# A change to a kernel

A Trainium2 kernel in raw Bass. Each change is traced through the code before it is run; then its result is given, and at the end why.

## The inputs

The reference program's inputs, by name, type and shape:

~~~text
L0_attn_x: float32 [8, 512, 128]
L0_attn_ln_gamma: float32 [128]
L0_attn_ln_beta: float32 [128]
L0_attn_W_in: float32 [128, 512]
L0_attn_conv_w: float32 [256, 1, 4]
L0_attn_conv_b: float32 [256]
L0_attn_A_log: float32 [16]
L0_attn_B_mat: float32 [16, 256]
L0_attn_C_mat: float32 [256, 16]
L0_attn_D_vec: float32 [256]
L0_attn_Wd: float32 [256, 256]
L0_attn_bd: float32 [256]
L0_attn_W_out: float32 [256, 128]
L0_ffn_router_w: float32 [128, 8]
L0_ffn_router_b: float32 [8]
L0_ffn_expert_w: float32 [8, 128, 128]
L0_ffn_expert_b: float32 [8, 128]
L1_attn_w_Q: float32 [128, 128]
L1_attn_w_K: float32 [128, 128]
L1_attn_w_V: float32 [128, 128]
L1_ffn_ew: float32 [6, 3]
L1_ffn_act_w: float32 [6]
L1_ffn_We: float32 [20, 128, 128]
L1_ffn_be: float32 [20, 128]
L1_ffn_Wq: float32 [6, 128, 128]
L1_ffn_Wk: float32 [6, 128, 128]
L1_ffn_Wv: float32 [6, 128, 128]
L1_ffn_Wo: float32 [6, 128, 128]
L1_ffn_ln_g: float32 [128]
L1_ffn_ln_b: float32 [128]
~~~

## The kernel

This version passes the check below. Parts that the changes do not touch are left out, as marked.

~~~python
from contextlib import ExitStack
import concourse.bass as bass
from concourse import mybir
F32 = mybir.dt.float32
F32R = mybir.dt.float32r
ACT = mybir.ActivationFunctionType
ALU = mybir.AluOpType
AX = mybir.AxisListType
P = 128
NB = 8
L = 512
D = 128
NT = L // P
# ... lines 14 to 23 left out
RING = 4
# ... lines 25 to 28 left out
HALF = P // 2
PAIRS = HU // 2
# ... lines 31 to 34 left out
def need(e, sem, value):
    if isinstance(value, int) and value <= 0:
        return
    e.wait_ge(sem, value)
def build(nc, a):
# ... lines 40 to 45 left out
    with ExitStack() as ctx:
        def sb(name, shape, dt=F32):
            return ctx.enter_context(nc.sbuf_tensor(name, shape, dt))
        def sem(name):
            return ctx.enter_context(nc.semaphore(name))
        bank_x = ctx.enter_context(nc.psum_tensor("bank_x", [P, 2, 1024], F32))
        bank_s = ctx.enter_context(nc.psum_tensor("bank_s", [P, 2, 512], F32))
        bank_o = ctx.enter_context(nc.psum_tensor("bank_o", [P, 512], F32))
        bank_m = ctx.enter_context(nc.psum_tensor("bank_m", [P, 512], F32))
        arena = -(-nc.sbuf_base // 32) * 32
        big = sb("big", [P, 30 * 1024])
        qst = nc.alloc_sbuf_tensor_at("qst", [P, RING, PAIRS, L], F32R, offset=arena)
        kst = nc.alloc_sbuf_tensor_at("kst", [P, RING, PAIRS, L], F32R, offset=arena + RING * PAIRS * L * 4)
        ident = sb("ident", [P, P])
        half = sb("half", [P, NT])
        eps_ln, eps_node = sb("eps_ln", [P, NT]), sb("eps_node", [P, NT])
        cv = sb("cv", [P, NH, KC + 4])
        cvh = sb("cvh", [P, NH, KC + 1])
        gb = sb("gb", [P, 2])
        alog = sb("alog", [P, 1])
        aneg = sb("aneg", [P, 2])
        w_in = sb("w_in", [P, 2 * DI])
        wd = sb("wd", [P, NH, DI])
        w_out = sb("w_out", [P, NH, D])
        woh = sb("woh", [P, NH, D])
        bmt = sb("bmt", [P, NH, NS])
        cmt = sb("cmt", [NS, DI])
        mean_w = sb("mean_w", [P, NS])
        rw = sb("rw", [P, NE])
        rb = sb("rb", [P, NE])
        rank = sb("rank", [P, NE])
        xw = sb("xw", [P, NE * D])
        xb = sb("xb", [NE, D])
        wc = sb("wc", [P, 3, P])
        lngb = sb("lngb", [P, 2, D])
# ... lines 81 to 84 left out
        at = sb("at", [P, 15 * 1024])
# ... lines 86 to 92 left out
        q_sb = [cut(L) for _ in range(RING)]
# ... lines 94 to 97 left out
        assert o[0] <= 15 * 1024, o
        atb = big[:, 24576:30720]
        o2 = [0]
        def cut2(n):
            o2[0] += n
            return atb[:, o2[0] - n:o2[0]]
        vaug = [at[:, o_ * 1024:(o_ + 1) * 1024].rearrange("p (c h m) -> p c h m", c=NT, h=HU) for o_ in (10, 11)]
        assert NT * HU * COL == 1024 and max(o[0], NODES * (PKC + WN + 1)) <= 10 * 1024
        ctx_sb = cut2(L)
        ctxT = cut2(L)
# ... lines 108 to 117 stand in the diff
        rs = cut2(NT)
        rs0 = cut2(NT)
        mv2 = cut2(NT * 2).rearrange("p (t s) -> p t s", t=NT)
        rs2, rs20 = cut2(NT), cut2(NT)
        stt2 = cut2(NT * 6).rearrange("p (t s) -> p t s", t=NT)
        nT, zn = cut2(L), cut2(L)
        assert o2[0] <= 6144, o2
        w0 = [0]
        def cutw(n):
            w0[0] += n
# ... lines 128 to 168 left out
        S = {}
# ... lines 170 to 172 left out
        def before(e, name, b, n=1):
# ... lines 174 to 187 left out
        names("f_", "x3_in", "tT_ps", "tT_ev", "mv", "rs", "rs_link", "nm", "z", "mv2", "rs2", "rs2_link", "y", "out", "link", "link2", "plink")
# ... lines 189 to 195 left out
        QC, QU = UC // RING, U // RING
        U_LAST = (NODES - 1) * NB
        kc, kn = Kind(), Kind()
        kc.node, kc.hd, kc.terms, kc.loads_qk, kc.loads_v = False, 8, TERMS_8, 1, 1
        kn.node, kn.hd, kn.terms, kn.loads_qk, kn.loads_v = True, 16, TERMS_16, 3, 2
        for c in (kc, kn):
            c.R = len(c.terms) * c.hd
            c.RS = max(c.R, 48)
            c.RM = c.RS + 2
            c.np_ = HU * c.hd
            c.scale = float(c.hd) ** -0.5
        def at_(c, q, r):
            x = Kind()
            x.q, x.r = q + r // RING, r % RING
            x.u = RING * x.q + x.r
            if isinstance(q, int):
                if not 0 <= x.u < U:
                    return None
                c = kc if x.u < UC else kn
            x.c, x.un = c, x.u - UC
            x.b = 2 * x.q + x.r // 2
            x.half = x.r % 2
            x.turn = x.q - QC * c.node
            return x
        def only(x, node):
            return x if x is not None and x.c.node == node else None
        def units(e, body):
            for q in range(QU):
                for r in range(RING):
                    body(None, q, r)
        def final(x):
            if x is None or not isinstance(x.un, int) or x.un < U_LAST:
                return None
            return x.un - U_LAST
        def stacked(x):
            n = 16 * 4 * len(x.c.terms) * (x.turn + 1)
            return n + 16 * 4 * len(kc.terms) * QC if x.c.node else n
# ... lines 233 to 241 left out
        def tile_of(n):
            return n // 2 % GH ^ 1, 2 * (n // 8) + n % 2
        def paced(x, node, first):
            return node if x.c.node else first
# ... lines 246 to 249 left out
        class Slots:
            def __init__(self):
                self.n, self.readers = 0, [None, None]
            def take(self, sem_=None, value=None):
                s_ = self.n % 2
                self.n += 1
                before_, self.readers[s_] = self.readers[s_], (sem_, value)
                return bank_x[:, s_, :], before_
        def staged(e, body, depth):
            for b in range(depth - 1):
                body(b)
            with e.Fori(depth - 1, NB) as it:
# ... lines 262 to 267 stand in the diff
        def _(sp):
            first_weights = ((cv[:, :, :], a["cv"]), (gb[:, :], a["gb"]), (w_in[:, :], a["w_in"]), (wd[:, :, :], a["wd"]),
                             (bmt[:, :, :], a["bmt"]), (w_out[:, :, :], a["w_out"]), (alog[:, :], a["alog"]))
            other_weights = ((cmt[:, :], a["cmt"]), (rw[:, :], a["rw"]), (rb[:, :], a["rb"]), (xw[:, :], a["xw"]), (xb[:, :], a["xb"]),
                             (wc[:, 0:2, :], a["wckq"]), (wc[:, 2, :], a["wcv"]), (lngb[:, 0, :], a["lng"]), (lngb[:, 1, :], a["lnb"]))
            assert (len(first_weights), len(other_weights)) == (N_W, N_W2)
            def weights(group, done):
                for dst, src in group:
                    sp.dma_start(dst, src).then_inc(done, 16)
            def row(t, i):
                return t[bass.ds(i, 1)].rearrange("o p n -> (o p) n")
            def when(*waits):
                for x, v in waits:
                    need(sp, x, v)
                    if not isinstance(v, int):
# ... lines 283 to 285 left out
            def body(b):
                if batch(b):
                    when((S["a_hn"], b + 1))
                    sp.dma_start(xt, tokens(a["x"], b)).then_inc(S["a_x"], 16)
                if isinstance(b, int) and b == 0:
                    weights(first_weights, s_w)
                if isinstance(b, int) and b == 1:
                    weights(other_weights, s_w2)
                    sp.dma_start(pk_sb, a["pk"].rearrange("c p n -> p c n")).then_inc(S["p_in"], 16)
                b = b - 3
                if batch(b):
                    when((S["a_mb_ev"], b + 2))
                    for t, first in ((0, COL), (1, 0)):
                        sp.dma_start(dB_d[bass.ds(b, 1)][:, :, t, :].rearrange("o n l -> (o n) l"),
                                     dbx[first:first + NS, :]).then_inc(S["a_dB_out"], 16)
            staged(sp, body, 4)
# ... lines 302 to 306 left out
            def load_qk(x):
                if x is None:
                    return
                t, done = st_qk[x.half], S[f"c_qk{x.half}"]
                when((S["c_kh_ps"], x.u - 1), *[(S["c_qh_ps"], x.un - 1)] * x.c.node)
                if x.c.node:
                    when((S["c_store"], 16 * (x.un + 1)))
                    sp.dma_start(t[:, 0:WA], row(w_d, x.un // NB)[:, 0:WA]).then_inc(done, 16)
                    sp.dma_start(t[:, WA:WA + L], row(nodes_d, x.un)).then_inc(done, 16)
                    sp.dma_start(t[:, WA + L:WA + 2 * L], row(nodes_d, (x.un // 40) * NB + x.un % NB)).then_inc(done, 16)
                else:
                    sp.dma_start(t[:, WA:WA + L], row(x2T_d, x.u // 2)).then_inc(done, 16)
            def load_v(x):
                if x is None:
                    return
                t, done = st_v[x.half], S[f"c_v{x.half}"]
                when((S["c_v_ev"], x.u - 1))
                if x.c.node:
                    when((S["c_store"], 16 * (x.un + 1)))
                    sp.dma_start(t[:, 0:P], row(w_d, x.un // NB)[:, WA:WA + P]).then_inc(done, 16)
                    sp.dma_start(t[:, P:P + L], row(nodes_d, ((x.un // NB + 1) // 2) * NB + x.un % NB)).then_inc(done, 16)
                else:
                    sp.dma_start(t[:, P:P + L], row(x2T_d, x.u // 2)).then_inc(done, 16)
# ... lines 330 to 332 left out
                    return
                when((S["c_wo_ev"], x.un - 1))
                sp.dma_start(st_o[x.half], row(w_d, x.un // NB)[:, WA + P:WN]).then_inc(S[f"c_o{x.half}"], 16)
            def rows_m(x, k):
                if x is None:
                    return
                when((S["c_mT_ev"], 2 * x.u + k + 1))
                for f in range(2):
                    sp.dma_start(qst[f * HALF + x.c.RS:f * HALF + x.c.RM, x.r, GH // 2 * k:GH // 2 * (k + 1), :].bitcast(F32),
                                 mT[16 * f:16 * (f + 1), :].bitcast(F32)).then_inc(S["c_m_dma"], 16)
# ... lines 343 to 348 stand in the diff
                when((S["c_ex"], 16 * (x.u - RING + 1)), (S["c_sp"], 2 * x.u + 1))
                def rows(to, of, i, part):
                    for f in range(2):
                        first = f * HALF + i * x.c.hd
                        sp.dma_start(to[first:first + x.c.hd, x.r, :, :].bitcast(F32),
                                     of[f * n // 2:(f + 1) * n // 2, part, :].bitcast(F32)).then_inc(done, 16)
                for i, (_, part) in enumerate(x.c.terms):
                    rows(kst, k_parts, i, part)
                if between is not None:
                    rows_m(*between)
                when((S["c_sp"], 2 * x.u + 2))
                for i, (part, _) in enumerate(x.c.terms):
                    rows(qst, q_parts, i, part)
# ... lines 362 to 390 left out
                when((S["f_y"], j + 1))
                sp.dma_start(tokens(a["out"], j), x3s.rearrange("p (t d) -> p t d", t=NT)).then_inc(S["f_out"], 16)
            def body(b):
                b0, b2 = b - 1, b - 3
                if batch(b0):
                    when((S["b_mv"], b0 + 1))
                    sp.dma_start(xt, tokens(a["x"], b0)).then_inc(S["b_x"], 16)
                if batch(b):
                    when((S["b_c_ps"], 2 * b + 1))
                    sp.dma_start(hsb, row(hs_d, b)).then_inc(S["b_hs"], 16)
# ... lines 401 to 430 stand in the diff
                load_x2(at_(c, q, r))
                store(at_(c, q, r - 1))
                load_o(at_(c, q, r + 1))
                load_x3(at_(c, q, r - 1))
                store_out(at_(c, q, r - 2))
                ahead, nxt = at_(c, q, r + 3), at_(c, q, r + 1)
                rows_m(nxt, 0)
                if ahead is None:
                    rows_m(nxt, 1)
                else:
                    stack(ahead, (nxt, 1))
                store_x3(at_(c, q, r - 1))
            units(sp, body)
            load_x3(at_(kn, QU - 1, RING - 1))
            for r in (RING - 2, RING - 1):
# ... lines 446 to 450 left out
        def _(pool):
# ... lines 452 to 478 left out
            def split(x):
                if x is None:
                    return
                base = UC + 2 * x.un if x.c.node else x.u
                before_ = at_(x.c, x.q, x.r - 1)
                if before_ is not None:
                    need(pool, S[f"c_stk{before_.r}"], stacked(before_))
                need(pool, S["c_kf_ev"], x.u + 1)
                pool.sem_inc(passed, 1)
                in_parts(kf, kp_, base, S["c_sp"], 1 if x.c.node else 2)
                if x.c.node:
                    need(pool, S["c_qf_ev"], x.un + 1)
                    pool.sem_inc(passed, 1)
                    in_parts(qf, qp, base + 1, S["c_sp"], 1)
            def residual_rstd(x):
                x = only(x, False)
                if x is None or not x.half:
                    return
                rstd(mv, rs0, rs, eps_ln[:, :], (S["c_mv"], x.b + 1), (S["c_plink"], x.b + 1), S["c_rs"])
            def body(b):
                b2 = b - 2
                if batch(b2):
# ... lines 501 to 521 stand in the diff
                j = final(x)
                if j is None:
                    return
                rstd(mv, rs0, rs, eps_node[:, :], (S["f_mv"], j + 1), (S["f_rs_link"], j + 1), S["f_rs"])
                need(pool, S["f_x3_in"], 16 * (j + 1))
                pool.tensor_tensor(x33, x33, b3, ALU.add).then_inc(S["f_plink"], 1)
                need(pool, S["f_nm"], j + 1)
                pool.tensor_tensor(z3, z3, g3, ALU.mult).then_inc(S["f_plink"], 1)
                need(pool, S["f_plink"], 2 * j + 2)
                pool.tensor_tensor(zn, zn, x2s, ALU.add).then_inc(S["f_z"], 1)
# ... lines 532 to 536 left out
            def body(c, q, r):
                residual_rstd(at_(c, q, r - 1))
                final_sum(at_(c, q, r - 1))
                split(at_(c, q, r + 3))
                final_rstd(at_(c, q, r - 1))
            units(pool, body)
            end = at_(kn, QU - 1, RING - 1)
# ... lines 544 to 546 left out
        def _(act):
# ... lines 548 to 552 left out
            def body(b):
                b0, b1, b2 = b, b - 1, b - 2
                if batch(b0):
                    now(act, "a_hT_ps", b0)
                    before(act, "a_win_ps", b0)
                    act.activation(hT, bank_m[:, :], ACT.Identity, bias=gb[:, 1:2], scale=gb[:, 0:1]).then_inc(S["a_hT_ev"], 1)
# ... lines 559 to 581 left out
            staged(act, body, 3)
# ... lines 583 to 586 left out
            def ev_qT(x):
# ... lines 588 to 591 left out
                need(act, S["c_wo_ev"], x.un - RING + 1)
                act.activation(q_sb[x.r], ring.take()[0][:, 0:L], ACT.Identity, bias=st_qk[x.half][:, 3 * P:3 * P + 1]).then_inc(S["c_q_ev"], 1)
            def ev_kh(x, src=None):
                if x is None:
                    return
                src = ring.take()[0][:, 0:L] if src is None else src
                need(act, S["c_kh_ps"], x.u + 1)
                if x.c.node:
                    need(act, S["c_sp"], 2 * x.u - 1)
                    act.activation(kf, src, ACT.Identity, bias=st_qk[x.half][:, 3 * P + 1:WA]).then_inc(S["c_kf_ev"], 1)
                else:
                    need(act, S["c_sp"], 2 * x.u)
                    act.activation(kf, src, ACT.Copy).then_inc(S["c_kf_ev"], 1)
# ... lines 605 to 611 left out
            def ev_v(x, src=None):
                if x is None:
                    return
                src = ring.take()[0] if src is None else src
                need(act, S["c_v_ps"], x.u + 1)
                need(act, S["c_pv_ps"], 4 * (x.u - 2) + 4)
                act.activation(vaug[x.half][:, :, :, 0:x.c.hd],
                               src[:, 0:NT * x.c.np_].rearrange("p (k h m) -> p k h m", k=NT, h=HU), ACT.Copy).then_inc(S["c_v_ev"], 1)
            def ev_m(x, k):
# ... lines 621 to 625 left out
                act.activation(mT[0:32, :], bank_m[0:32, 0:P], ACT.Copy).then_inc(S["c_mT_ev"], 1)
# ... lines 627 to 668 left out
            def body(b):
                b1, b2 = b - 1, b - 2
                if batch(b1):
                    now(act, "b_xT_ps", b1)
                    before(act, "b_e_ps", b1, NT)
                    act.activation(hT, bank_m[:, :], ACT.Copy).then_inc(S["b_xT_ev"], 1)
                if batch(b2):
                    scale(b2, NT - 1)
                if batch(b1):
# ... lines 678 to 681 left out
                                       accum_out=sm[:, t:t + 1]).then_inc(S["b_ex"], 1)
                    now(act, "b_mg", b1)
                    scale(b1, 0)
                    now(act, "b_mgT_ps", b1)
                    before(act, "b_yb_ps", b1)
                    act.activation(mgT, bank_m[0:NE, :], ACT.Copy).then_inc(S["b_mgT_ev"], 1)
                    scale(b1, 1)
                if batch(b2):
                    now(act, "b_x2T_ps", b2)
                    before(act, "b_outT", b2, 16)
# ... lines 692 to 704 stand in the diff
                    for i in range(8):
                        exp(x, k, i)
                        if i == paced(x, 1, 3):
                            ev_pv(*((last, 1) if k == 0 else (x, 0)))
                        if i == 1:
                            ev_m(*led_group(c, q, r, k))
                        if k == 0:
                            if i == paced(x, 2, 7):
                                ev_v(at_(c, q, r + 1))
                            if i == 6:
                                ev_cT(last)
                        else:
                            if i == 1:
                                ev_final(last)
                            if i == 2:
                                ev_qT(ahead)
                                ev_kh(only(ahead, False))
                            if i == 6:
                                ev_kh(only(ahead, True))
                            if i == 7:
                                ev_qh(ahead)
                                ev_x3T(last)
            units(act, body)
            end = at_(kn, QU - 1, RING - 1)
# ... lines 729 to 732 left out
        def _(pe):
# ... lines 734 to 736 left out
            def body(b):
                b0, b1, b2 = b, b - 1, b - 2
                if batch(b0):
                    now(pe, "a_hn", b0)
                    before(pe, "a_hT_ev", b0)
                    for t in range(NT):
                        mm = pe.transpose(bank_m[:, t * P:(t + 1) * P], hn[:, t * P:(t + 1) * P], ident[:, :])
# ... lines 744 to 757 left out
                if batch(b1):
                    now(pe, "a_xs", b1)
                    before(pe, "a_z_ev", b1, NH)
                    for h in range(NH):
                        for k in range(NH):
                            mm = pe.matmul(bank_s[:, h, :], wd[:, k, h * P:(h + 1) * P], xs_at(b1, k),
                                           start=(k == 0), stop=(k == NH - 1))
                    mm.then_inc(S["a_z_ps"], 1)
            staged(pe, body, 3)
# ... lines 767 to 770 left out
            for c in range(NODES):
                pe.matmul(bx0[:, c * P:(c + 1) * P], wv(c, "WeKT"), wv(c, "WkP"), start=True, stop=True)
                pe.matmul(bx1[:, c * P:(c + 1) * P], wv(c, "WeVT"), wv(c, "Wv"), start=True, stop=True)
                pe.matmul(bank_s[:, 0, c:c + 1], wv(c, "WkP"), vec(c, 1), start=True, stop=True)
                mm = pe.matmul(bank_s[:, 0, NODES + c:NODES + c + 1], wv(c, "Wv"), vec(c, 2), start=True, stop=True)
# ... lines 776 to 781 left out
            reader = [None]
            def misc(sem_, value):
                if reader[0] is not None:
                    need(pe, *reader[0])
                reader[0] = (sem_, value)
            ring = Slots()
            def slot(sem_, value):
                to, before_ = ring.take(sem_, value)
# ... lines 790 to 800 left out
            def proj_kh(x, to=None):
                if x is None:
                    return
                t = st_qk[x.half]
                need(pe, S[f"c_qk{x.half}"], loaded(x, kn.loads_qk))
                if to is None:
                    to = slot(S["c_kf_ev"], x.u + 1)[:, 0:L]
                else:
                    misc(S["c_kf_ev"], x.u + 1)
                w, src = (t[:, 2 * P:3 * P], t[:, WA + L:WA + 2 * L]) if x.c.node else (wc[:, x.half, :], t[:, WA:WA + L])
                pe.matmul(to, w, src, start=True, stop=True).then_inc(S["c_kh_ps"], 1)
# ... lines 812 to 818 left out
            def value(x, to=None):
                if x is None:
                    return
                t, n = st_v[x.half], x.c.np_
                need(pe, S[f"c_v{x.half}"], loaded(x, kn.loads_v))
                if to is None:
                    to = slot(S["c_v_ev"], x.u + 1)
                else:
                    misc(S["c_v_ev"], x.u + 1)
                w = t[:, 0:P] if x.c.node else wc[:, 2, x.half * n:(x.half + 1) * n]
                for k in range(NT):
                    mm = pe.matmul(to[:, k * n:(k + 1) * n], t[:, P + k * P:P + (k + 1) * P], w, start=True, stop=True)
                mm.then_inc(S["c_v_ps"], 1)
            def scores(x, k, n):
                if x is None:
                    return
                N = 16 * (2 * x.u + k) + n
                if k == 0 and n == 0:
                    need(pe, S[f"c_stk{x.r}"], stacked(x))
                need(pe, S["c_red"], N - 1)
                j, t = tile_of(n)
                h, f = head_of(k, j)
                rows = slice(f * HALF, f * HALF + x.c.RS)
                pe.matmul(bank_s[:, n % 2, :], qst[rows, x.r, h, t * P:(t + 1) * P], kst[rows, x.r, h, :],
                          start=True, stop=True).then_inc(S["c_s_ps"], 1)
            def maxima(x, k):
# ... lines 845 to 849 left out
                pe.transpose(bank_m[0:32, 0:P], mp[:, 0:32], ident[:, :]).then_inc(S["c_mT_ps"], 1)
            def scoresT(x, k, i):
# ... lines 852 to 854 left out
                rows = slice(f * HALF, f * HALF + x.c.RM)
# ... lines 856 to 858 left out
                for j in range(2):
                    kc_ = 2 * kp + j
                    mm = pe.matmul(sec(to, j), kst[rows, x.r, h, kc_ * P:(kc_ + 1) * P],
                                   qst[rows, x.r, h, :], start=True, stop=True)
# ... lines 863 to 879 left out
            def turn(x, k):
# ... lines 881 to 885 left out
                for t in range(NT):
                    mm = pe.transpose(bank_m[:, t * P:(t + 1) * P], ot_sb[:, t * P:(t + 1) * P], ident[:, :])
# ... lines 888 to 897 left out
            def out_proj(x):
# ... lines 899 to 904 left out
                pe.matmul(bank_m[:, :], st_o[x.half][:, 0:P], ctxT, start=True, stop=True).then_inc(S["c_wo_ps"], 1)
# ... lines 906 to 923 left out
            def experts(b, t):
                need(pe, S["b_sc"], NT * b + t)
                for j in range(2):
                    mm = pe.matmul(sec(bank_x[:, t % 2, :], j), hT[:, t * P:(t + 1) * P], xw[:, j * 512:(j + 1) * 512],
                                   start=True, stop=True)
                mm.then_inc(S["b_e_ps"], 1)
            def states(b, h):
                pe.matmul(bank_s[:, h, :], cmt[:, h * P:(h + 1) * P], hsb, start=True, stop=True).then_inc(S["b_c_ps"], 1)
            def body(b):
                b0, b1, b2 = b, b - 1, b - 2
# ... lines 934 to 939 stand in the diff
                if batch(b0):
                    now(pe, "b_hs", b0, 16)
                    before(pe, "b_y", b0)
                    need(pe, S["b_acc"], b0)
                    states(b0, 0)
                if batch(b1):
                    now(pe, "b_xT_ev", b1)
                    for t in range(NT):
                        mm = pe.matmul(bank_m[:, t * NE:(t + 1) * NE], hT[:, t * P:(t + 1) * P], rw[:, :], start=True, stop=True)
                    mm.then_inc(S["b_lg_ps"], 1)
# ... lines 950 to 954 left out
                if batch(b1):
                    now(pe, "b_mg", b1)
                    for t in range(NT):
                        mm = pe.transpose(bank_m[0:NE, t * P:(t + 1) * P], lgm[:, t, :], ident[:, :])
                    mm.then_inc(S["b_mgT_ps"], 1)
                if batch(b0):
                    now(pe, "b_y", b0)
                    before(pe, "b_mv", b0)
                    for t in range(NT):
                        for k in range(NH):
                            mm = pe.matmul(bank_o[:, t * P:(t + 1) * P], yh[:, k, t * P:(t + 1) * P], woh[:, k, :],
                                           start=(k == 0), stop=(k == NH - 1))
                    mm.then_inc(S["b_yo_ps"], 1)
                if batch(b1):
                    experts(b1, 2)
                    now(pe, "b_mgT_ev", b1)
# ... lines 971 to 979 stand in the diff
                    for t in range(NT):
                        mm = pe.transpose(bank_m[:, t * P:(t + 1) * P], x2w[:, t * P:(t + 1) * P], ident[:, :])
# ... lines 982 to 1000 stand in the diff
                x, last, ahead = at_(c, q, r), at_(c, q, r - 1), at_(c, q, r + 3)
                steps = paced(x, 2, 4)
                for k in range(2):
                    for i in range(8):
                        one, two = led(c, q, r, k, i)
                        scores(*one)
                        scoresT(x, k, i)
                        scores(*two)
                        if i == 1:
                            maxima(*led_group(c, q, r, k))
# ... lines 1011 to 1014 left out
                        if k == 0:
                            if i == paced(x, 2, 7):
                                value(at_(c, q, r + 1))
# ... lines 1018 to 1021 left out
                        else:
                            if i == 1:
                                turn_final(last)
                            if i == 2:
                                proj_q(ahead)
                                proj_kh(only(ahead, False))
                            if i == 6:
                                proj_kh(only(ahead, True))
# ... lines 1030 to 1032 left out
            units(pe, body)
            end = at_(kn, QU - 1, RING - 1)
# ... lines 1035 to 1041 left out
        def _(dve):
# ... lines 1043 to 1074 left out
            def body(b):
# ... lines 1076 to 1098 left out
                if batch(b1):
                    now(dve, "a_z_ps", b1)
                    before(dve, "a_mb_ps", b1)
                    for h in range(NH):
                        dve.tensor_scalar(rl[:, h, :], bank_s[:, h, :], cv[:, h, KC + 2:KC + 3], None, ALU.add).then_inc(S["a_z_ev"], 1)
# ... lines 1104 to 1117 left out
            staged(dve, body, 4)
# ... lines 1119 to 1125 left out
            for c in range(NODES):
                po = po_sb[:, c, :]
                dve.tensor_scalar(po[:, 0:P], wv(c, "WeQ"), vec(c, 3), None, ALU.mult)
                dve.tensor_copy(po[:, P:2 * P], wv(c, "WqP"))
                dve.tensor_scalar(po[:, 2 * P:3 * P], bx0[:, c * P:(c + 1) * P], vec(c, 4), None, ALU.mult)
                dve.tensor_scalar(po[:, 3 * P:3 * P + 1], vec(c, 0), vec(c, 3), None, ALU.mult)
                dve.tensor_scalar(po[:, 3 * P + 1:WA], bank_s[:, 0, c:c + 1], vec(c, 4), None, ALU.mult)
                dve.tensor_scalar(po[:, WA:WA + P], bx1[:, c * P:(c + 1) * P], vec(c, 5), None, ALU.mult)
                dve.tensor_scalar(bv_sb[:, c:c + 1], bank_s[:, 0, NODES + c:NODES + c + 1], vec(c, 5), None, ALU.mult)
                i = dve.tensor_scalar(po[:, WA + P:WA + 2 * P], wv(c, "Wo"), vec(c, 6), None, ALU.mult)
# ... lines 1136 to 1141 stand in the diff
                if batch(b1):
                    now(dve, "b_lg_ps", b1)
                    B.count(dve.tensor_tensor(lg, bank_m[:, 0:NT * NE].rearrange("p (t e) -> p t e", t=NT),
                                              rb[:, :].unsqueeze(1).broadcast_to([P, NT, NE]), ALU.add))
                    B.wait()
                    B.count(dve.tensor_reduce(mx, lg, AX.X, ALU.max))
                    B.wait()
                    dve.tensor_scalar(nmx, mx, -1.0, None, ALU.mult).then_inc(S["b_lg"], 1)
                if batch(b0):
                    with_d(b0, 0, A)
# ... lines 1152 to 1157 left out
                if batch(b2):
                    now(dve, "b_red", b2, NT)
                    now(dve, "b_acc", b2)
                    C.count(dve.tensor_tensor(tg[:, 1, :], tg[:, 1, :], esum, ALU.add))
                if batch(b1):
# ... lines 1163 to 1165 left out
                    B.count(dve.tensor_reduce(fm, lgm, AX.X, ALU.max))
                    B.wait()
                    B.count(dve.tensor_tensor(lgm, lgm, fm.unsqueeze(2).broadcast_to([P, NT, NE]), ALU.is_equal))
                    now(dve, "b_ex", b1, NT)
                    B.count(dve.reciprocal(mx, sm))
                    B.wait()
                    dve.tensor_tensor(lgm, lgm, mx.unsqueeze(2).broadcast_to([P, NT, NE]), ALU.mult).then_inc(S["b_mg"], 1)
                if batch(b0):
                    with_d(b0, 1, A)
                    A.wait()
                    dve.tensor_tensor(flat(yh), flat(yh), halves(sg_all, b0), ALU.mult).then_inc(S["b_y"], 1)
# ... lines 1177 to 1182 stand in the diff
                    now(dve, "b_x", b0, 16)
                    now(dve, "b_yo_ps", b0)
                    before(dve, "b_x1", b0)
                    A.count(dve.scalar_tensor_tensor(tg[:, 0, :], xtf, 2.0, bank_o[:, :], ALU.mult, ALU.add))
                    A.wait()
                    stats(tg[:, 0, :], sta, mva, A.sem, A.base(), S["b_mv"])
                if batch(b2):
                    now(dve, "b_rs2", b2)
                    before(dve, "b_x2T_ps", b2)
                    before(dve, "b_out", b2, 16)
                    normalise(x2w, tg[:, 1, :], mvb, rsb, S["b_x2"])
                if batch(b1):
# ... lines 1195 to 1197 left out
                    dve.tensor_tensor(tg[:, 1, :], bank_s[:, 0, :], hn, ALU.add).then_inc(S["b_acc"], 1)
                if batch(b0):
                    now(dve, "b_rs", b0)
                    before(dve, "b_xT_ps", b0)
                    before(dve, "b_acc", b0)
                    normalise(hn, tg[:, 0, :], mva, rsa, S["b_x1"])
                if batch(b1):
                    expert_sum(b1, 2)
            def with_d(b, h, A):
                now(dve, "b_c_ps", b, 2, h + 1)
                A.count(dve.scalar_tensor_tensor(yh[:, h, :], xs_all[:, bass.ds((b * NH + h) * L, L)], cv[:, h, KC + 1:KC + 2],
                                                 bank_s[:, h, :], ALU.mult, ALU.add))
# ... lines 1210 to 1223 stand in the diff
                G = 2 * x.u + k
                of = nm[:, k, :].rearrange("p (f n) -> p f n", f=2)
                if step == 0:
                    need(dve, S["c_red"], 16 * G + 16)
                    need(dve, S["c_mT_ps"], G)
                    dve.tensor_copy(mp_r[:, :, 0, :], of).then_inc(S["c_link"], 1)
                if step == 1:
                    need(dve, S["c_link"], G + 1)
                    dve.tensor_tensor(mp_r[:, :, 1, :], of, mp_r[:, :, 0, :], ALU.subtract).then_inc(S["c_nm_ok"], 1)
            o4 = bank_m[:, :].rearrange("p (t h m) -> p t h m", t=NT, h=GH)
            def divide(x, k, step):
# ... lines 1235 to 1244 left out
                first = k * w if x.c.node else x.half * 2 * w + k * w
                dst = ctx_sb.rearrange("p (t m) -> p t m", t=NT)[:, :, first:first + w]
# ... lines 1247 to 1249 left out
            def node_out(x):
# ... lines 1251 to 1258 left out
                dve.scalar_tensor_tensor(no_sb, bank_m[:, :], st_o[x.half][:, P:P + 1], q_sb[x.r], ALU.add, ALU.add).then_inc(S["c_wo_ev"], 1)
# ... lines 1260 to 1275 left out
            def final_norm(x, step):
# ... lines 1277 to 1280 left out
                    need(dve, S["f_tT_ev"], j + 1)
                    stats(nT, stt, mv, S["f_link"], NT * j, S["f_mv"])
                if step == 1:
                    need(dve, S["f_rs"], j + 1)
                    need(dve, S["f_y"], j)
                    normalise(zn, nT, mv, rs, S["f_nm"])
                if step == 2:
                    need(dve, S["f_z"], j + 1)
                    stats(zn, stt2, mv2, S["f_link2"], NT * j, S["f_mv2"])
                if step == 3:
# ... lines 1291 to 1297 stand in the diff
            for n in range(16):
                reduce(at_(kc, 0, 0), 1, n)
            for step in range(2):
                parts(at_(kc, 0, 0), 1, step)
            for n in range(4):
                reduce(at_(kc, 0, 1), 0, n)
            def body(c, q, r):
                x, last = at_(c, q, r), at_(c, q, r - 1)
                for k in range(2):
                    for i in range(8):
                        for j, group in enumerate(led(c, q, r, k, i)):
                            if i == paced(x, 4, 6):
                                divide(*((last, 1) if k == 0 else (x, 0)), j)
                            reduce(*group)
                            if i == 6:
                                parts(*read_group(c, q, r, k), j)
                        if (k, i) == (0, paced(x, 5, 7)):
                            residual(last, 0)
                        if (k, i) == (1, 0):
                            residual(last, 1)
                            node_out(last)
                        if (k, i) == (1, 3):
                            residual(last, 2)
                            final_norm(last, 0)
                        if (k, i) == (1, 5):
                            final_norm(last, 1)
                        if (k, i) == (0, 1):
                            final_norm(at_(c, q, r - 2), 2)
                        if (k, i) == (0, 7):
                            final_norm(at_(c, q, r - 2), 3)
            units(dve, body)
            end, last = at_(kn, QU - 1, RING - 1), at_(kn, QU - 1, RING - 2)
# ... lines 1330 to 1336 left out
def kernel(**inputs):
# ... lines 1338 to 1345 left out
    wckq = np.stack([np.concatenate([dims_first(i["L1_attn_w_" + w][:, h * 64:(h + 1) * 64], HU) for w in "KQ"], 1)
# ... lines 1347 to 1351 left out
    pk, first = [], 0
    We, be = i["L1_ffn_We"], i["L1_ffn_be"]
    for c in range(NODES):
        n = min(c + 1, 5)
        eq, ek, ev = first + n - 1, first, first + n // 2
        first += n
# ... lines 1358 to 1361 left out
    arrays = {
        "x": i["L0_attn_x"], "cv": cv, "gb": np.stack([i["L0_attn_ln_gamma"], i["L0_attn_ln_beta"]], 1),
# ... lines 1364 to 1368 left out
        "lng": rows(i["L1_ffn_ln_g"]), "lnb": rows(i["L1_ffn_ln_b"]), "pk": np.stack(pk),
# ... lines 1370 to 1377 left out
~~~

## The check

Each version is built for the chip and then run in the instruction-level simulator with its race detector on. The run must end, and the outputs must be finite and agree with the reference within bounds. A version can fail by a data race, a semaphore race, a deadlock, NaN or inf, wrong values, a read of memory that it has not written, or a refusal by the build. The simulator fills memory that was never written with NaN and refuses most reads of bytes that still belong to an earlier tile.

## Change 1, to the kernel above

~~~diff
--- before.py
+++ after.py
@@ -108,10 +108,10 @@
         no_sb = cut2(L)
         x2s = cut2(L)
         x3s = cut2(L)
-        nm = cut2(32).rearrange("p (g n) -> p g n", g=2)
-        mp = cut2(32)
+        nm = sb("nm", [P, 2, 16])
+        mp = sb("mp", [P, 32])[:, :]
         mp_r = mp.bitcast(F32R).rearrange("p (f s n) -> p f s n", f=2, s=2)
-        mT = cut2(P).bitcast(F32R)
+        mT = sb("mT", [P, P])[:, :].bitcast(F32R)
         rec = cut2(16).rearrange("p (t h) -> p t h", t=NT)
         stt = cut2(NT * 6).rearrange("p (t s) -> p t s", t=NT)
         mv = cut2(NT * 2).rearrange("p (t s) -> p t s", t=NT)
@@ -262,6 +262,9 @@
                 body(it)
             for b in range(NB, NB + depth - 1):
                 body(b)
+        def in_a_row(body, depth):
+            for b in range(NB + depth - 1):
+                body(b)
         def batch(b):
             return not isinstance(b, int) or 0 <= b < NB
         @block.sync
@@ -343,6 +346,8 @@
             def stack(x, between=None):
                 if x is None:
                     return
+                if isinstance(x.u, int) and x.u < RING:
+                    sp.wait_ge(S["c_ones"], 5 * x.u + 5)
                 n = x.c.np_
                 done = S[f"c_stk{x.r}"]
                 k_parts, q_parts = (kp_, qp) if x.c.node else (kp_[0:n], kp_[n:2 * n])
@@ -401,30 +406,26 @@
                 if isinstance(b, int) and b == 1:
                     sp.wait_ge(S["p_ev"], 2)
                     sp.dma_start(w_d.rearrange("c p n -> p c n"), po_sb).then_inc(S["p_out"], 16)
-                if isinstance(b, int) and b == NB + 1:
-                    sp.wait_ge(S["b_outT"], 16 * (NB - 2) + 1)
+                if b == 5:
+                    sp.wait_ge(S["b_outT"], 16 * 2 + 1)
                     sp.wait_ge(S["p_out"], 16)
-                    load_qk(at_(kc, 0, 0))
-                    load_qk(at_(kc, 0, 1))
-                    load_v(at_(kc, 0, 0))
-                if isinstance(b, int) and b == NB + 2:
-                    sp.wait_ge(S["c_ones"], 5 * RING)
-                    stack(at_(kc, 0, 0))
+                    for u in range(2):
+                        load_qk(at_(kc, 0, u))
+                        load_v(at_(kc, 0, u))
                 if batch(b2):
                     when((S["b_x2"], b2 + 2))
                     sp.dma_start(row(x2_d, b2), x2w).then_inc(S["b_out"], 16)
                     when((S["b_x2T_ev"], b2 + 2))
                     sp.dma_start(row(x2T_d, b2), x2Tw).then_inc(S["b_outT"], 16)
-            staged(sp, body, 4)
+                if NB <= b < NB + 2:
+                    load_qk(at_(kc, 0, b - NB + 2))
+                    stack(at_(kc, 0, b - NB))
+            in_a_row(body, 4)
+            stack(at_(kc, 0, 2))
+            rows_m(at_(kc, 0, 0), 0)
+            rows_m(at_(kc, 0, 0), 1)
             sp.wait_ge(S["b_out"], 16 * NB + 1)
             sp.wait_ge(S["b_outT"], 16 * NB + 1)
-            load_v(at_(kc, 0, 1))
-            load_qk(at_(kc, 0, 2))
-            stack(at_(kc, 0, 1))
-            rows_m(at_(kc, 0, 0), 0)
-            load_qk(at_(kc, 0, 3))
-            stack(at_(kc, 0, 2))
-            rows_m(at_(kc, 0, 0), 1)
             def body(c, q, r):
                 load_qk(at_(c, q, r + 4))
                 load_v(at_(c, q, r + 2))
@@ -501,21 +502,19 @@
                     rstd(mvb, rsb0, rsb, eps_ln[:, :], (S["b_mv2"], b2 + 2), (S["b_rs2_link"], b2 + 2), S["b_rs2"])
                 if batch(b):
                     rstd(mva, rsa0, rsa, eps_ln[:, :], (S["b_mv"], b + 2), (S["b_rs_link"], b + 2), S["b_rs"])
-                if isinstance(b, int) and b == NB:
-                    pool.wait_ge(S["b_y"], NB + 1)
-                    pool.wait_ge(S["b_rs2"], NB)
-                    for r in range(RING):
-                        pool.memset(kst[:, r, :, :].bitcast(F32), 1.0).then_inc(S["c_ones"], 1)
-                        pool.wait_ge(S["c_ones"], 5 * r + 1)
-                        for f in range(2):
-                            first = f * HALF + kc.R
-                            for t in (kst, qst):
-                                pool.memset(t[first:first + kc.RS - kc.R, r, :, :].bitcast(F32), 0.0).then_inc(S["c_ones"], 1)
-                        pool.wait_ge(S["c_ones"], 5 * r + 5)
-                    split(at_(kc, 0, 0))
-            staged(pool, body, 3)
-            split(at_(kc, 0, 1))
-            split(at_(kc, 0, 2))
+                if b in (2, 4, 6, 8):
+                    r = b // 2 - 1
+                    pool.wait_ge(S["b_y"], 2 * r + 3)
+                    pool.memset(kst[:, r, :, :].bitcast(F32), 1.0).then_inc(S["c_ones"], 1)
+                    pool.wait_ge(S["c_ones"], 5 * r + 1)
+                    for f in range(2):
+                        first = f * HALF + kc.R
+                        for t in (kst, qst):
+                            pool.memset(t[first:first + kc.RS - kc.R, r, :, :].bitcast(F32), 0.0).then_inc(S["c_ones"], 1)
+                    pool.wait_ge(S["c_ones"], 5 * r + 5)
+                if b >= NB - 1:
+                    split(at_(kc, 0, b - NB + 1))
+            in_a_row(body, 3)
             g3, b3 = (lngb[:, j, :].unsqueeze(1).broadcast_to([P, NT, D]) for j in range(2))
             z3, x33 = (t.rearrange("p (t d) -> p t d", t=NT) for t in (zn, x2s))
             def final_sum(x):
@@ -692,13 +691,12 @@
                     act.activation(x2Tw, bank_m[:, :], ACT.Copy).then_inc(S["b_x2T_ev"], 1)
                 if batch(b1):
                     scale(b1, 2)
-                if isinstance(b, int) and b == NB:
-                    ev_kh(at_(kc, 0, 0), bank_m[:, :])
-            staged(act, body, 3)
-            ev_v(at_(kc, 0, 0), bank_m[:, :])
-            ev_kh(at_(kc, 0, 1), bank_m[:, :])
+                if b == NB - 1:
+                    ev_v(at_(kc, 0, 0), bank_m[:, :])
+                if NB - 2 <= b <= NB:
+                    ev_kh(at_(kc, 0, b - NB + 2), bank_m[:, :])
+            in_a_row(body, 3)
             ev_m(at_(kc, 0, 0), 0)
-            ev_kh(at_(kc, 0, 2), bank_m[:, :])
             def body(c, q, r):
                 x, last, ahead = at_(c, q, r), at_(c, q, r - 1), at_(c, q, r + 3)
                 for k in range(2):
@@ -934,6 +932,8 @@
                 if batch(b1):
                     now(pe, "b_x1", b1)
                     need(pe, S["b_x2T_ev"], b1)
+                    if reader[0] is not None:
+                        need(pe, *reader[0])
                     for t in range(NT):
                         mm = pe.transpose(bank_m[:, t * P:(t + 1) * P], hn[:, t * P:(t + 1) * P], ident[:, :])
                     mm.then_inc(S["b_xT_ps"], 1)
@@ -971,9 +971,13 @@
                     for t in range(NT):
                         mm = pe.matmul(bank_s[:, 0, t * P:(t + 1) * P], mgT[:, t * P:(t + 1) * P], xb[:, :], start=True, stop=True)
                     mm.then_inc(S["b_yb_ps"], 1)
+                if b == NB + 1:
+                    pe.wait_ge(S["b_acc"], NB + 1)
+                    for n in range(8):
+                        scores(at_(kc, 0, 0), 0, n)
                 if batch(b2):
                     now(pe, "b_x2", b2)
-                    if isinstance(b, int) and b == NB + 1:
+                    if b == NB + 1:
                         misc(S["b_x2T_ev"], NB + 1)
                     else:
                         before(pe, "b_x2T_ev", b2)
@@ -982,19 +986,17 @@
                     mm.then_inc(S["b_x2T_ps"], 1)
                 if batch(b1):
                     experts(b1, 3)
-                if isinstance(b, int) and b == NB:
-                    reader[0] = (S["b_x2T_ev"], NB)
-                    proj_kh(at_(kc, 0, 0), bank_m[:, :])
-            staged(pe, body, 3)
-            pe.wait_ge(S["c_ones"], 5 * RING)
-            value(at_(kc, 0, 0), bank_m[:, :])
-            proj_kh(at_(kc, 0, 1), bank_m[:, :])
-            for n in range(16):
+                if NB - 2 <= b <= NB:
+                    reader[0] = (S["b_x2T_ev"], b)
+                    if b == NB - 1:
+                        value(at_(kc, 0, 0), bank_m[:, :])
+                    proj_kh(at_(kc, 0, b - NB + 2), bank_m[:, :])
+            in_a_row(body, 3)
+            for n in range(8, 16):
                 scores(at_(kc, 0, 0), 0, n)
             maxima(at_(kc, 0, 0), 0)
             for n in range(16):
                 scores(at_(kc, 0, 0), 1, n)
-            proj_kh(at_(kc, 0, 2), bank_m[:, :])
             for n in range(4):
                 scores(at_(kc, 0, 1), 0, n)
             def body(c, q, r):
@@ -1136,6 +1138,13 @@
             i.then_inc(S["p_ev"], 1)
             dve.wait_ge(S["p_mm"], 2)
             dve.tensor_copy(po_sb[:, :, WN - 1], bank_o[:, 0:NODES]).then_inc(S["p_ev"], 1)
+            def reduce(x, k, n):
+                if x is None:
+                    return
+                need(dve, S["c_s_ps"], 16 * (2 * x.u + k) + n + 1)
+                j, t = tile_of(n)
+                at_n = j % 2 * 8 + j // 2 * NT + t
+                dve.tensor_reduce(nm[:, k, at_n:at_n + 1], bank_s[:, n % 2, :], AX.X, ALU.max, negate=True).then_inc(S["c_red"], 1)
             def body(b):
                 b0, b1, b2 = b, b - 1, b - 2
                 A, B, C = Links("b_link", 2 + 1 + NT, b0), Links("b_link2", 7, b1), Links("b_link3", 1 + NT, b2)
@@ -1177,6 +1186,9 @@
                 if batch(b2):
                     C.wait()
                     stats(tg[:, 1, :], sta, mvb, C.sem, C.base(), S["b_mv2"])
+                if b == NB + 1:
+                    for n in range(8):
+                        reduce(at_(kc, 0, 0), 0, n)
                 if batch(b1):
                     expert_sum(b1, 0)
                 if batch(b0):
@@ -1210,14 +1222,7 @@
             def expert_sum(b, t):
                 now(dve, "b_sc", b, NT, t + 1)
                 dve.tensor_reduce(esum[:, t * D:(t + 1) * D], scaled[t % 2].rearrange("p e d -> p d e"), AX.X, ALU.add).then_inc(S["b_red"], 1)
-            staged(dve, body, 3)
-            def reduce(x, k, n):
-                if x is None:
-                    return
-                need(dve, S["c_s_ps"], 16 * (2 * x.u + k) + n + 1)
-                j, t = tile_of(n)
-                at_n = j % 2 * 8 + j // 2 * NT + t
-                dve.tensor_reduce(nm[:, k, at_n:at_n + 1], bank_s[:, n % 2, :], AX.X, ALU.max, negate=True).then_inc(S["c_red"], 1)
+            in_a_row(body, 3)
             def parts(x, k, step):
                 if x is None:
                     return
@@ -1291,7 +1296,7 @@
                     need(dve, S["f_rs2"], j + 1)
                     need(dve, S["f_out"], 16 * j)
                     normalise(x3s, zn, mv2, rs2, S["f_y"])
-            for n in range(16):
+            for n in range(8, 16):
                 reduce(at_(kc, 0, 0), 0, n)
             for step in range(2):
                 parts(at_(kc, 0, 0), 0, step)
~~~

### Trace

1. Hunks in order.
- 108: `nm`, `mp`, `mT` leave `atb` (`big[:, 24576:30720]`) for their own SBUF tensors; later `cut2` offsets shift down.
- 262: `in_a_row`, an unrolled loop, b = 0..NB+depth-2.
- 343: `stack` waits `c_ones >= 5u+5` for u < 4.
- 401 (sync): `load_qk`, `load_v` of units 0, 1 at b=5 behind `b_outT >= 33`; `load_qk(2)`, `stack(0)` at b=8; `load_qk(3)`, `stack(1)` at b=9; `stack(2)`, `rows_m` after the loop.
- 501 (pool): memsets of ring slot r at b=2r+2 behind `b_y >= 2r+3`; the `b_rs2 >= NB` wait goes; `split(0..2)` at b=7, 8, 9.
- 692 (act): `ev_kh(0..2)` at b=6, 7, 8; `ev_v(0)` at b=7; both read `bank_m`.
- 934, 971, 982 (pe): a wait on `reader[0]`; `scores` 0..7 into `bank_s` at b=9; `proj_kh`, `value` into `bank_m` at b=6..8; the `c_ones >= 20` wait goes.
- 1136 to 1296 (dve): `reduce` 0..7 at b=9, 8..15 after the loop.

2. Counter bias. Pool's `rstd` waits `(S["b_mv"], b + 2)` for batch b, and the old code waits `b_y >= NB + 1` for all batches. So the `b_` counters start one up: batch b done reads b+2, and a DMA counter reads 16n+1 after n stores. `names` is left out.

3. Does the first new wait name a settled value? `sp.wait_ge(S["b_outT"], 16 * 2 + 1)` stands at b=5, before that trip's store (b2=2). Sync has issued the stores of batches 0 and 1 only, so 33 is the full count and no later increment can fill it. Units 0 and 1 both read `row(x2T_d, x.u // 2)` = row 0. Closed.

4. Loads at b=8 and 9. `load_qk(2)` and `load_qk(3)` read row 1, also covered by 33. `load_qk(2)` overwrites `st_qk[0]` behind `c_kh_ps >= 1`, given by `proj_kh(0)` at PE b=6; `load_qk(3)` waits `c_kh_ps >= 2`, PE b=7. Unit 3's buffer is `st_qk[1]`, whose reader is that matmul. The main loop starts with `load_qk(r + 4)`, row 2, behind the kept `b_outT >= 129`. `st_qk`, `st_v`, `kf`, `kp_` are allocated in left-out lines, and `q_sb` comes from `cut`, bounded with `vaug` in `at`; whether any phase-b buffer shares them is not printed.

5. Do the early memsets destroy live data? `qst` and `kst` sit at `arena`, on top of `big`. The slot size is PAIRS*L floats, with `PAIRS = HU // 2`; HU is left out. The wait `b_y >= 2r+3` means batches 0..2r+1 have passed `b_y`: r=0 needs batch 1, r=3 needs batch 7. The instruction behind `b_y` reads `halves(sg_all, b0)`, after `with_d` read `xs_all` at `(b * NH + h) * L`. Two batches per slot matches a layout where each array holds 8 batches over the 4 slots of `qst` or `kst`. The allocation of `xs_all` and `sg_all` is left out, as is what the dropped `b_rs2 >= NB` protected.

6. Pool progress. At b=2 it needs `b_y >= 3` (batch 1, DVE trip 1), already implied by `rstd` on `b_mv >= 4`. At b=8 it needs 9, batch 7, DVE trip 7. `c_ones` runs 1+4 per slot: 5, 10, 15, 20, matching `5 * x.u + 5`. `stack(3)` in the main loop (q=0, r=0, `r + 3`) waits 20. The wait PE lost is replaced through `stack` and `c_stk{r}`, which `scores` waits on at k=0, n=0.

7. `bank_m` hand-over on PE. Trip 6: after the x2T transposes of batch 4, `reader[0] = (b_x2T_ev, 6)`, which is batch 4 evacuated (4+2); `misc` waits it and sets `(c_kf_ev, 1)`. Trip 7 opens with the new `need(pe, *reader[0])`, so the transposes of batch 6 wait for `ev_kh(0)`. Trip 7 ends with `b_x2T_ev >= 7`, `value(0)`, reader `(c_v_ev, 1)`, then `proj_kh(1)` waiting it, reader `(c_kf_ev, 2)`. Act's order in trip 7 is `ev_v(0)`, `ev_kh(1)`, the same. Trip 8 opens on `c_kf_ev >= 2`, ends with `proj_kh(2)`, reader `(c_kf_ev, 3)`. Trip 9 has no b1; `misc(b_x2T_ev, 9)` waits `c_kf_ev >= 3` before the transposes. In trips 1..6 `reader[0]` is None unless left-out lines set it. Between trip start and the wait, only the b1 block touches `bank_m`.

8. Deadlock chain through `kf`. `ev_kh(u)` waits `c_sp >= 2u`. `ev_kh(0)`: nothing. `ev_kh(1)` (act trip 7) needs `split(0)`, at pool b=7 after `rstd` on `b_mv2 >= 7` (DVE trip 7, batch 5) and `b_mv >= 9` (DVE trip 7, batch 7). DVE trip 7 needs PE trip 7 up to `b_yo_ps`, which needs act trip 7's early part and `c_kf_ev >= 1`; none of it needs the tail of act trip 7. No cycle.

9. Chain through `stack(0)`. `ev_kh(2)` (act trip 8) needs `split(1)` at pool b=8, which waits `c_stk0`, so `stack(0)` at sync b=8. Before it sync waits `b_x2 >= 7` and `b_x2T_ev >= 7` (batch 5, trip 7), `c_kh_ps >= 1`, `c_ones >= 5`, `c_sp >= 2`. All come from trip 7 or earlier. Pool b=8 also needs `b_mv2 >= 8`, DVE trip 8, whose `b_red` and `b_acc` waits for batch 6 depend on `scale(6, 3)` early in act trip 8. PE trip 8 `proj_kh(2)` needs `load_qk(2)`, sync b=8, reachable. `stack(1)` at sync b=9 needs batch 6's `b_x2T_ev` (act trip 8, before `ev_kh(2)`) and `c_sp >= 4`. `split(2)` at pool b=9 follows `rstd` on `b_mv2 >= 9`, which DVE trip 9 issues before the new reduces. The chain resolves.

10. Sync b=10 stores batch 7 behind PE trip 9, which needs `scores` 0..7: `c_stk0`, and `c_red >= N-1`. DVE trip 9 runs `reduce` 0..7, then `normalise` for `b_x2`; PE waits `b_x2` only after score 7, which needs `c_red >= 6`. Consistent.

11. `bank_s` at trip 9. Last phase-b readers: `with_d` for batch 7 (trip 7) and the `b_acc` add for batch 7 (trip 8, reading `bank_s[:, 0, :]`). `pe.wait_ge(S["b_acc"], NB + 1)` is batch 7 done; PE already waited `b_y` for batch 7 in trip 7, covering `bank_s[:, 1, :]`. The Trainium skill, page "PSUM — Partial Sum Buffer", requires guarding by bank, and each half is one bank. Closed by that wait.

12. `nm` is written at trip 9 while phase b may still hold the top of `big`; it now has its own tensor. Growth is 128+128+512 bytes per partition; the total cannot be formed. `mp` and `mT` keep their `bitcast(F32R)` views, and each is written by `parts` or `ev_m` before its read. `rows_m(0, 0)` writes rows RS..RM of `qst` slot 0, after `stack(0)` saw `c_ones >= 5`.

13. Every printed wait has a reachable producer and a settled value, and no printed pair of accesses is unordered. The riskiest new access is the memset of `kst`/`qst` slot r over `big` during phase b, closed by `pool.wait_ge(S["b_y"], 2 * r + 3)`; next come the early writes to `vaug`, and to `st_qk` and `kf`, whose placement is unprinted. A data race there remains possible. The forecast is a pass.

Verdict before the run: it passes the check (chance of passing: 66 in 100).

### Result

The version passed the check. It also gave the right result on a Trainium2 chip.

## Why change 1 passed

A near version failed with a data race:

~~~text
RaceCondition: Serialization hazard (Pool instruction with Q7 core 0 writing SBUF partitions 32-47 then Pool instruction with Q7 core 2 writing SBUF partitions 32-47): the earlier instruction is Pool instruction #57 and engine Pool is only synchronized with Pool instructions through #55 when the current instruction issues; two Q7 cores both reading, or both writing, the same 16 SBUF partitions at the same time can corrupt data and hang the Pool engine (seen on trn2 hardware). Make the Pool engine wait for the earlier instruction's completion before it issues the current one.
Earlier instruction:
[cut]
~~~

From that version to this one:

~~~diff
--- before.py
+++ after.py
@@ -512,4 +512,5 @@
                         for t in (kst, qst):
                             pool.memset(t[first:first + kc.RS - kc.R, r, :, :].bitcast(F32), 0.0).then_inc(S["c_ones"], 1)
+                    pool.wait_ge(S["c_ones"], 5 * r + 5)
                 if b >= NB - 1:
                     split(at_(kc, 0, b - NB + 1))
~~~

The fragile place is Pool's memset block, now inside the phase-b loop at b = 2, 4, 6, 8. The zero memsets start at `first = f * HALF + kc.R`. Q7 cores count from the operand's start partition, so the message's core 0 on partitions 32-47 implies `kc.R` = 32 (`TERMS_8` is not printed) with `RS` = 48. An instruction starting at partition 0 writes those partitions with core 2.

The rule comes from the message: two cores must not both write, or both read, the same 16 partitions at once, so Pool waits for completion. The Trainium skill, page "GPSIMD Engine Reference", states the related fact that consecutive Pool instructions are no barrier between cores.

The numbering fits. #55 is likely the 1.0 memset, covered by `5 * r + 1`; #57 is then the `qst` zero memset for f=0. The later instruction is not printed; it is likely the next trip's `rstd`, whose body is left out.

`pool.wait_ge(S["c_ones"], 5 * r + 5)` holds Pool until all four zero memsets complete. The near version lacks it. The kernel before the change had the same wait after each slot. The wait in `stack` on the same count holds only the sync engine. The hazard is real on trn2; the near version on a chip: not run.

The trace in hindsight. The forecast was right, but the trace missed the nearest risk. One clause of step 9 is false: only the `b_red` wait for batch 6 depends on `scale(6, 3)`. `b_acc` for batch 6 comes from DVE's own add in trip 7, ahead of `b_x1` for batch 7, which act trip 8 needs (through `b_xT_ps`) before it reaches that `scale`. The chain still resolves, and the other steps hold when recounted. Steps 5 and 7 to 11 carried the forecast. Step 6 counted `c_ones` (5, 10, 15, 20) for `stack` alone and never tested Pool's memsets against their Pool neighbours, so `5 * r + 5` was not named as closing the Q7 hazard; step 13 ranked these memsets first, but only for what they overwrite in `big`.

Steps 2, 4 and 5 rested on left-out lines: the counter bias, the placement of `st_qk` and `kf`, and a guessed layout of `xs_all` and `sg_all`. The pass shows no race found at those places or at the dropped `b_rs2` wait, and that the SBUF growth of step 12 fits.

To carry over. When Pool instructions are moved among other Pool work, compare the start partitions of neighbours: where they differ and both write, or both read, the same 16 partitions, check that a wait or an explicit drain on Pool itself covers the earlier instruction's completion. A wait on the earlier instruction's count by another engine does not order the Q7 cores.
